# A change to a kernel

A Trainium2 kernel in Tile for eight cores. Each change is traced through the code before it is run; then its result is given, and at the end why.

## The inputs

From the reference program:

~~~python
kernel_name = 'mk_adaln_ffn_d2_seqx_r8_296993'
~~~

The reference program's inputs, by name, type and shape, before any split over the cores:

~~~text
x: bfloat16 [32, 32, 512]
cond_128: bfloat16 [32, 128]
fside_S_0: bfloat16 [32]
L0_cond_weight: bfloat16 [32, 8, 9]
L0_cond_c_weight: bfloat16 [32, 128]
L0_ffn_w_gate: bfloat16 [8, 170, 64]
L0_ffn_w_up: bfloat16 [8, 170, 64]
L0_ffn_w_down: bfloat16 [8, 64, 170]
L1_cond_W0: bfloat16 [128, 128]
L1_cond_b0: bfloat16 [128]
L1_cond_W1: bfloat16 [128, 128]
L1_cond_b1: bfloat16 [128]
L1_cond_W2: bfloat16 [128, 8]
L1_cond_b2: bfloat16 [8]
L1_cond_weight: bfloat16 [8, 32, 32, 1]
L1_cond_bias_k: bfloat16 [8, 32]
L1_ffn_gate_w: bfloat16 [32, 512]
L1_ffn_expert_w: bfloat16 [32, 512, 512]
L1_ffn_expert_b: bfloat16 [32, 512]
~~~

## The kernel

This version passes the check below.

~~~python
import numpy as np
import ml_dtypes
from concourse import bass, mybir
from concourse.kernels.custom_comms.operand import get_peer_info
from concourse.libnrt import PhysicalAddress
F32 = mybir.dt.float32
BF = mybir.dt.bfloat16
U32 = mybir.dt.uint32
I32 = mybir.dt.int32
AF = mybir.ActivationFunctionType
ALU = mybir.AluOpType
AX = mybir.AxisListType
ET = mybir.EngineType
GROUPS = [list(range(8))]
CAP = 32
NW = 8 * 170 * 64
def input_shard_spec():
    ax = ("core_a", "core_b", "hbm")
    pair = ("core_a", "core_b")
    return {
        "x": (ax, None, None),
        "cond_128": (ax, None),
        "L0_ffn_w_gate": (pair, "hbm", None),
        "L0_ffn_w_up": (pair, "hbm", None),
        "L0_ffn_w_down": (pair, None, "hbm"),
    }
def _signs():
    tr = [(1, 2, 3), (1, 4, 5), (1, 7, 6), (2, 4, 6), (2, 5, 7), (3, 4, 7), (3, 6, 5)]
    s = np.zeros((8, 8), np.float32)
    s[0, :] = 1.0
    for i in range(1, 8):
        s[i, i] = 1.0
        s[i, 0] = -1.0
    for a, b, c in tr:
        for p, q, r in ((a, b, c), (b, c, a), (c, a, b)):
            s[q, r] = 1.0
            s[p, r] = -1.0
    return s
S = _signs()
def _variants():
    out = []
    for a in range(4):
        pats, idx = [], []
        for k in range(8):
            p = (S[2 * a, k], S[2 * a + 1, k])
            if p not in pats:
                pats.append(p)
            idx.append(pats.index(p))
        out.append((pats, idx))
    return out
VAR = _variants()
_COLS = {}
def _pack(name, parts):
    at, cols = 0, []
    for n, v in parts.items():
        v = np.asarray(v, np.float32)
        _COLS[n] = (name, at, at + v.shape[1])
        at += v.shape[1]
        cols.append(v)
    return np.concatenate(cols, 1).astype(ml_dtypes.bfloat16)
def _consts():
    p = np.arange(128)
    sg = np.zeros((128, 16))
    for a in range(4):
        for v, (s0, s1) in enumerate(VAR[a][0]):
            sg[:64, a * 4 + v] = s0
            sg[64:, a * 4 + v] = s1
    second = {
        "sgn": sg,
        "pm": np.broadcast_to(np.array([-1.0, 1.0, -1.0, 1.0])[None, :], (128, 4)),
        "m32": p[:, None] // 32 == np.arange(4)[None, :],
        "dI": p[:, None] % 32 == np.arange(32)[None, :],
        "io0": np.broadcast_to(np.arange(0, 32)[None, :], (128, 32)),
        "io1": np.broadcast_to(np.arange(1, 33)[None, :], (128, 32)),
    }
    third = {"krep": np.arange(8)[:, None] == np.arange(256)[None, :] // 32}
    return _pack("c2", second), _pack("c3", third)
def _down_blocks(i, kap):
    j0 = i & 1
    want = [(j0, S[i, 2 * kap]), (1 - j0, S[i, 2 * kap + 1])]
    have = [(0, 1), (1, 1), (0, -1), (1, -1), (0, 1), (1, 1), (0, -1)]
    for f in range(7):
        for l in range(f + 1, 7):
            if have[f] == want[0] and have[l] == want[1]:
                return f, l + 1, l - f
    raise AssertionError
def kernel(tc, ins, outs):
    nc = tc.nc
    out = outs[0]
    V, A, G, T, SY = nc.vector, nc.scalar, nc.gpsimd, nc.tensor, nc.sync
    c2, c3 = _consts()
    t2 = nc.inline_tensor(c2, name="consts2")
    t3 = nc.inline_tensor(c3, name="consts3")
    tz = nc.inline_tensor(np.zeros((128, 3584), ml_dtypes.bfloat16), name="zeros")
    with tc.sbuf_pool(name="sb", bufs=1) as sb, tc.psum_pool(name="ps", bufs=8) as ps:
        def pt(shape=(128, 512), dt=F32):
            return ps.tile(list(shape), dt, name="pt", tag="pt")
        def ptb():
            return pt((128, 1024), BF)
        def st(shape, dt=BF, name=None):
            return sb.tile(list(shape), dt, name=name)
        C2 = st([128, c2.shape[1]], name="C2")
        C3 = st([8, c3.shape[1]], name="C3")
        tiles = {"c2": C2, "c3": C3}
        K = {n: tiles[w][:, a:b] for n, (w, a, b) in _COLS.items()}
        wgu = st([85, 2, 3, 64], name="wgu")
        wd = st([128, 85], name="wd")
        xp = st([128, 520], name="xp")
        wcv = st([8, 32, 9], name="wcv")
        cd = st([4, 128], name="cd")
        ccw = st([32, 128], name="ccw")
        fs = st([1, 32], name="fs")
        W0 = st([128, 128], name="W0")
        W1 = st([128, 128], name="W1")
        W2 = st([128, 8], name="W2")
        b0 = st([1, 128], name="b0")
        b1 = st([1, 128], name="b1")
        b2 = st([1, 8], name="b2")
        wc = st([128, 2, 32], name="wc")
        bk = st([8, 32], name="bk")
        gw = st([32, 512], name="gw")
        eb = st([32, 512], name="eb")
        SY.dma_start(out=wgu[:, 0, 0:2, :], in_=ins["L0_ffn_w_gate"].rearrange("j o d -> o j d"))
        A.dma_start(out=wgu[:, 1, 0:2, :], in_=ins["L0_ffn_w_up"].rearrange("j o d -> o j d"))
        SY.dma_start(out=wd[:], in_=ins["L0_ffn_w_down"].rearrange("j d h -> (j d) h"))
        A.dma_start(out=wcv[:], in_=ins["L0_cond_weight"].rearrange("o c t -> c o t"))
        SY.dma_start(out=cd[:], in_=ins["cond_128"][:, :])
        ew = [st([128, 4, 512], name=f"ew{e}") for e in range(4)]
        pid = SY.partition_id()
        def load_ew(e, d0, d1):
            SY.dma_start(
                out=ew[e][:, :, d0:d1],
                in_=ins["L1_ffn_expert_w"][bass.ds(pid * 4 + e, 1), :, d0:d1].rearrange("e (c p) d -> p (e c) d", p=128),
            )
        load_ew(0, 0, 256)
        SY.dma_start(out=C2[:], in_=t2[:, :])
        SY.dma_start(out=W0[:], in_=ins["L1_cond_W0"][:, :])
        SY.dma_start(out=W1[:], in_=ins["L1_cond_W1"][:, :])
        SY.dma_start(out=W2[:], in_=ins["L1_cond_W2"][:, :])
        SY.dma_start(out=b2[:], in_=ins["L1_cond_b2"][:].unsqueeze(0))
        SY.dma_start(out=C3[:], in_=t3[:, :])
        SY.dma_start(out=bk[:], in_=ins["L1_cond_bias_k"][:, :])
        SY.dma_start(out=wc[:], in_=ins["L1_cond_weight"].rearrange("(h k) o i u -> (k o) h (i u)", h=2))
        SY.dma_start(out=gw[:], in_=ins["L1_ffn_gate_w"][:, :])
        SY.dma_start(out=eb[:], in_=ins["L1_ffn_expert_b"][:, :])
        D = st([128, 8, 448], name="D")
        SY.dma_start(out=D[85:128].rearrange("p r f -> p (r f)"), in_=tz[0:43, :])
        every = [st([128, 7, 256], name=f"every{i}") for i in range(2)]
        for i in range(2):
            SY.dma_start(out=every[i][:].rearrange("p r f -> p (r f)"), in_=tz[:, 0:1792])
        onest = st([128, 128], name="onest")
        G.memset(onest[:], 1.0)
        masks = {}
        def mask(name, rows, src, pattern, op, base, mult):
            if name not in masks:
                masks[name] = st([rows, 128], name=name)
            G.affine_select(
                out=masks[name][:], in_=src, pattern=pattern, compare_op=op, fill=0.0, base=base, channel_multiplier=mult
            )
            K[name] = masks[name][:]
        mask("ident", 128, onest[:], [[1, 128]], ALU.is_equal, 0, -1)
        mask("rep8", 8, onest[0:8, :], [[0, 16], [1, 8]], ALU.is_equal, 0, -1)
        mask("m8", 128, onest[:], [[-8, 16], [0, 8]], ALU.is_ge, 0, 1)
        mask("m8", 128, K["m8"], [[8, 16], [0, 8]], ALU.is_ge, 7, -1)
        mask("tri", 128, onest[:], [[1, 128]], ALU.is_ge, 0, -1)
        with tc.manual_schedule(engines={ET.PE, ET.Activation, ET.DVE}):
            _body(tc, nc, ins, out, locals())
def _body(tc, nc, ins, out, env):
    V, A, G, T, SY = nc.vector, nc.scalar, nc.gpsimd, nc.tensor, nc.sync
    sb, st, pt, ptb, K = env["sb"], env["st"], env["pt"], env["ptb"], env["K"]
    ident, iot0, iot1 = K["ident"], K["io0"], K["io1"]
    wgu, wd, xp, wcv = env["wgu"], env["wd"], env["xp"], env["wcv"]
    cd, ccw, fs, W0, W1, W2 = (env[n] for n in ("cd", "ccw", "fs", "W0", "W1", "W2"))
    b0, b1, b2, wc, bk, gw, eb, ew = (env[n] for n in ("b0", "b1", "b2", "wc", "bk", "gw", "eb", "ew"))
    every = env["every"]
    warm = st([128, 512], name="warm")
    V.memset(warm[:], 0.0)
    halves = st([128, 128], F32, name="halves")
    V.memset(halves[:], 0.5 / NW)
    acc = st([128, 3], F32, name="acc")
    V.memset(acc[:], 0.0)
    ones = env["onest"][:]
    hT, D = st([128, 8, 2, 128], name="hT"), env["D"]
    V.memset(hT[64:128].rearrange("p k q f -> p (k q f)").bitcast(F32), 0.0)
    V.memset(xp[:, 0:4], 0.0)
    V.memset(xp[:, 516:520], 0.0)
    dum = st([128, 2], F32, name="dum")
    A.activation(dum[:, 0:1], halves[:, 0:1], AF.Gelu)
    A.dma_start(out=xp[:, 4:516], in_=ins["x"].rearrange("n c l -> (n c) l"))
    def busy(n):
        p = pt()
        for _ in range(n):
            T.matmul(p[:], lhsT=warm[:, 0:128], rhs=warm[:], start=True, stop=True)
    busy(8)
    for m in range(2):
        V.tensor_reduce(
            acc[0:85, m : m + 1], wgu[:, m, 0:2, :].rearrange("p j d -> p (j d)"), axis=AX.X, op=ALU.add, apply_absolute_value=True
        )
    V.tensor_reduce(acc[:, 2:3], wd[:], axis=AX.X, op=ALU.add, apply_absolute_value=True)
    accs = st([128, 8, 3], F32, name="accs")
    with tc.collective(replica_groups=GROUPS, shared_outs=[accs[:]], sems=1) as cc:
        inc = cc.remote_dma_broadcast_einops(accs[:], acc[:], remote_sem=cc.sems[0], repeat="R p f -> S p R f")
        cc.wait_inc(cc.sems[0], inc, acquire=[accs[:]])
    G.dma_start(out=b0[:], in_=ins["L1_cond_b0"][:].unsqueeze(0))
    G.dma_start(out=b1[:], in_=ins["L1_cond_b1"][:].unsqueeze(0))
    wt = st([128, 9, 128], name="wt")
    wr = st([128, 8, 128], name="wr")
    wv = wcv[:].rearrange("c o t -> c t o")
    def conv_w(t0, n):
        p = pt()
        T.matmul(
            p[:, 0 : n * 128],
            lhsT=K["rep8"][0:8, :],
            rhs=wv[:, t0 : t0 + n, :].unsqueeze(2).to_broadcast([8, n, 4, 32]),
            start=True,
            stop=True,
        )
        return p[:, 0 : n * 128]
    def blocks(eng, t0, n, src):
        eng.tensor_tensor(
            wt[:, t0 : t0 + n, :],
            src,
            K["m8"].unsqueeze(1).to_broadcast([128, n, 128]),
            ALU.mult,
        )
    A.copy(wgu[:, :, 2, :], wgu[:, :, 0, :])
    A.dma_start(out=ccw[:], in_=ins["L0_cond_c_weight"][:, :])
    A.dma_start(out=fs[:], in_=ins["fside_S_0"][:].unsqueeze(0))
    p = ptb()
    pv = p[:, 0 : 4 * 86].rearrange("p (g c) -> p g c", c=86)
    for m in range(2):
        for par in range(2):
            T.transpose(
                pv[:, m * 2 + par, 0:85], wgu[:, m, par : par + 2, :].rearrange("p j d -> p (j d)"), ident[0:85, 0:85]
            )
    ur = st([128, 2, 170], name="ur")
    A.copy(ur[:].rearrange("p m (g c) -> p (m g) c", c=85), pv[:, :, 0:85])
    psum = pt()
    T.matmul(psum[:, 0:24], lhsT=halves[:], rhs=accs[:].rearrange("p r f -> p (r f)"), start=True, stop=True)
    p = ptb()
    T.transpose(p[:, 0:4], cd[:], ident[0:4, 0:4])
    T.transpose(p[:, 4:36], ccw[:], ident[0:32, 0:32])
    cT = st([128, 36], name="cT")
    A.copy(cT[:], p[:, 0:36])
    cr = st([128, 4, 32], name="cr")
    G.tensor_tensor(
        cr[:],
        cT[:, 0:4].unsqueeze(2).to_broadcast([128, 4, 32]),
        cT[:, 4:36].unsqueeze(1).to_broadcast([128, 4, 32]),
        ALU.mult,
    )
    G.tensor_tensor(cr[0:1], cr[0:1], fs[:].unsqueeze(1).to_broadcast([1, 4, 32]), ALU.add)
    A.copy(wr[:, 0:4, :].rearrange("p t f -> p (t f)"), conv_w(0, 4))
    s2 = st([128, 3], F32, name="s2")
    ns2 = st([128, 3], F32, name="ns2")
    sums = psum[:, 0:24].rearrange("p (r f) -> p f r", f=3)
    V.tensor_reduce(s2[:], sums, axis=AX.X, op=ALU.add)
    V.tensor_reduce(ns2[:], sums, axis=AX.X, op=ALU.add, negate=True)
    w4 = conv_w(4, 4)
    w8 = conv_w(8, 1)
    hi = st([128, 2, 170], name="hi")
    us = [st([128, 170], name=f"us{m}") for m in range(2)]
    U = st([128, 8, 340], name="U")
    for m in range(2):
        V.tensor_scalar(hi[:, m], ur[:, m], s2[:, m : m + 1], None, ALU.is_gt)
    for m in range(2):
        V.scalar_tensor_tensor(us[m][:], ur[:, m], ns2[:, m : m + 1], hi[:, m], ALU.is_lt, ALU.subtract)
    with tc.collective(replica_groups=GROUPS, shared_outs=[U[:]], sems=2) as cc:
        incs = [
            cc.remote_dma_broadcast_einops(
                U[:, :, m * 170 : m * 170 + 170], us[m][:], remote_sem=cc.sems[m], repeat="R p f -> S p R f"
            )
            for m in range(2)
        ]
        for m in range(2):
            cc.wait_inc(cc.sems[m], incs[m], acquire=[U[:, :, m * 170 : m * 170 + 170]])
    pdr = ptb()
    T.transpose(pdr[0:85, 0:128], wd[:], ident)
    xs = st([128, 4, 4, 128], name="xs")
    crf = cr[:].rearrange("p n c -> p (n c)")
    def variants(a, v0):
        nv = min(len(VAR[a][0]) - v0, 2)
        V.tensor_tensor(
            xs[:, a, v0 : v0 + nv, :],
            pcv[a][:, 0:128].unsqueeze(1).to_broadcast([128, nv, 128]),
            K["sgn"][:, a * 4 + v0 : a * 4 + v0 + nv].unsqueeze(2).to_broadcast([128, nv, 128]),
            ALU.mult,
        )
    def taps(a, t0, t1):
        for t in range(t0, t1):
            T.matmul(
                pcv[a][:, 0:128], lhsT=xp[:, a * 128 + t : a * 128 + t + 128], rhs=wt[:, t, :], start=(t == 0), stop=False
            )
    WT = [st([128, 4, 512], name=f"WT{e}") for e in range(4)]
    def expert_t(e, c2, p=None, k0=0, k1=8):
        p = ptb() if p is None else p
        for k in range(k0, k1):
            c, oc = divmod(k, 4)
            T.transpose(
                p[:, k * 128 : k * 128 + 128], ew[e][:, oc, (c2 * 2 + c) * 128 : (c2 * 2 + c + 1) * 128], ident
            )
        return e, c2, p
    def expert_c(held, eng):
        e, c2, p = held
        dst = WT[e][:, c2 * 2 : c2 * 2 + 2, :].rearrange("p c f -> p (c f)")
        if eng is A:
            A.copy(dst, p[:])
        else:
            eng.tensor_copy(dst, p[:])
    held = expert_t(0, 0)
    p = pt()
    T.matmul(p[:, 0:4], lhsT=W0[:], rhs=cT[:, 0:4], start=True, stop=False)
    T.matmul(p[:, 0:4], lhsT=b0[:], rhs=ones[0:1, 0:4], start=False, stop=True)
    h1 = st([128, 4], name="h1")
    A.copy(wr[:, 4:8, :].rearrange("p t f -> p (t f)"), w4)
    A.activation(h1[:], p[:, 0:4], AF.Gelu)
    expert_c(held, A)
    blocks(V, 0, 4, wr[:, 0:4, :])
    blocks(V, 4, 4, wr[:, 4:8, :])
    blocks(V, 8, 1, w8.unsqueeze(1))
    pcv = [pt() for _ in range(4)]
    for a in range(4):
        taps(a, 0, 4)
    p = pt()
    T.matmul(p[:, 0:4], lhsT=W1[:], rhs=h1[:], start=True, stop=False)
    T.matmul(p[:, 0:4], lhsT=b1[:], rhs=ones[0:1, 0:4], start=False, stop=True)
    h2 = st([128, 4], name="h2")
    A.activation(h2[:], p[:, 0:4], AF.Gelu)
    A.activation(dum[:, 1:2], halves[:, 0:1], AF.Silu)
    dr = st([85, 128], name="dr")
    A.copy(dr[:], pdr[0:85, 0:128])
    for a in range(4):
        taps(a, 4, 9)
        T.matmul(pcv[a][:, 0:128], lhsT=ones, rhs=crf, start=False, stop=True)
        variants(a, 0)
    nsg = st([128, 1], F32, name="nsg")
    fin = st([128, 1], F32, name="fin")
    V.tensor_scalar(nsg[:], s2[:, 0:1], -2.0, None, ALU.mult)
    for a in range(1, 4):
        variants(a, 2)
    h = st([128, 8, 2, 85], name="h")
    U5 = U[:].rearrange("p (b h) (m q o) -> p b h q m o", h=2, m=2, q=2)
    def gate_up(k, between=None):
        p = pt()
        for a in range(4):
            if a == 3 and between:
                between()
            m = (2 * a) ^ k
            T.matmul(
                p[:, 0:340],
                lhsT=xs[:, a, VAR[a][1][k], :],
                rhs=U5[:, m // 2, :, m % 2],
                start=(a == 0),
                stop=(a == 3),
            )
        p4 = p[:, 0:340].rearrange("p (h m o) -> p h m o", h=2, m=2)
        sl = sb.tile([128, 2, 85], F32, name="sl", tag="sl", bufs=3)
        A.activation(sl[:], p4[:, :, 0, :], AF.Silu, scale=nsg[:, 0:1])
        V.tensor_tensor(h[:, k], p4[:, :, 1, :], sl[:], ALU.mult)
    def h_t(k):
        p = ptb()
        for q in range(2):
            T.transpose(p[0:85, q * 128 : (q + 1) * 128], h[:, k, q, :], ident)
        dst = hT[0:85, k, :, :].rearrange("p q f -> p (q f)")
        if k % 2 == 0:
            A.copy(dst, p[0:85, 0:256])
        else:
            V.tensor_copy(dst, p[0:85, 0:256])
    gT = st([128, 4, 32], name="gT")
    p, pgt = pt(), ptb()
    def small():
        for c in range(4):
            T.transpose(pgt[:, c * 32 : c * 32 + 32], gw[:, c * 128 : (c + 1) * 128], ident[0:32, 0:32])
        T.matmul(p[0:4, 0:8], lhsT=h2[:], rhs=W2[:], start=True, stop=False)
        T.matmul(p[0:4, 0:8], lhsT=ones[0:1, 0:4], rhs=b2[:], start=False, stop=True)
    gate_up(0, small)
    sv = st([4, 4], F32, name="sv")
    zt = st([4, 8], F32, name="zt")
    rz = st([4, 8], F32, name="rz")
    sm = st([4, 8], F32, name="sm")
    V.tensor_reduce(sv[:, 0:1], p[0:4, 0:8], axis=AX.X, op=ALU.max, negate=True)
    V.tensor_scalar(zt[:], p[0:4, 0:8], sv[:, 0:1], None, ALU.add)
    A.activation(zt[:], zt[:], AF.Tanh, scale=0.5)
    hd = st([85, 128], name="hd")
    td = st([85, 128], name="td")
    ds = st([85, 512], name="ds")
    V.tensor_scalar(hd[:], dr[:], s2[0:85, 2:3], None, ALU.is_gt)
    gate_up(1)
    V.scalar_tensor_tensor(td[:], dr[:], ns2[0:85, 2:3], hd[:], ALU.is_lt, ALU.subtract)
    G.tensor_tensor(
        ds[:].rearrange("p (v f) -> p v f", v=4),
        td[:].unsqueeze(1).to_broadcast([85, 4, 128]),
        K["pm"][0:85, :].unsqueeze(2).to_broadcast([85, 4, 128]),
        ALU.mult,
    )
    V.scalar_tensor_tensor(fin[:], s2[:, 1:2], -4.0, s2[:, 2:3], ALU.mult, ALU.mult)
    with tc.collective(replica_groups=GROUPS, shared_outs=[D[0:85]], sems=1) as cc:
        inc = cc.remote_dma_broadcast_einops(D[0:85], ds[:, 0:448], remote_sem=cc.sems[0], repeat="R p f -> S p R f")
        cc.wait_inc(cc.sems[0], inc, acquire=[D[0:85]])
    for e in range(4):
        d0 = 0 if e else 256
        G.tensor_copy(ew[e][0:1, 0, d0 : d0 + 1], D[0:1, 0, 0:1])
        env["load_ew"](e, d0, 512)
    V.tensor_scalar(rz[:], zt[:], -1.0, 1.0, ALU.mult, ALU.add)
    V.reciprocal(rz[:], rz[:])
    gate_up(2)
    h_t(0)
    V.scalar_tensor_tensor(sm[:], zt[:], 1.0, rz[:], ALU.add, ALU.mult)
    V.tensor_reduce(sv[:, 1:2], sm[:], axis=AX.X, op=ALU.add)
    gate_up(3)
    h_t(1)
    V.reciprocal(sv[:, 2:3], sv[:, 1:2])
    V.tensor_copy(gT[:].rearrange("p c e -> p (c e)"), pgt[:, 0:128])
    att = st([4, 8], name="att")
    V.tensor_scalar(att[:], sm[:], sv[:, 2:3], None, ALU.mult)
    gate_up(4)
    h_t(2)
    gate_up(5)
    h_t(3)
    p = ptb()
    T.transpose(p[0:8, 0:4], att[:], ident[0:4, 0:4])
    attT = st([8, 4], name="attT")
    V.tensor_copy(attT[:], p[0:8, 0:4])
    R = st([8, 4, 32], name="R")
    V.tensor_tensor(
        R[:],
        attT[:].unsqueeze(2).to_broadcast([8, 4, 32]),
        bk[:].unsqueeze(1).to_broadcast([8, 4, 32]),
        ALU.mult,
    )
    Rm = R[:].rearrange("p n o -> p (n o)")
    gate_up(6)
    h_t(4)
    gate_up(7)
    h_t(5)
    pk = pt()
    for hf in range(2):
        T.matmul(pk[:, hf * 4 : hf * 4 + 4], lhsT=K["krep"][:, hf * 128 : hf * 128 + 128], rhs=attT[:], start=True, stop=True)
    pab = pk[:, 128:129]
    T.matmul(pab, lhsT=Rm, rhs=ones[0:8, 0:1], start=True, stop=True)
    ab = st([128, 1], F32, name="ab")
    E = st([128, 8, 32], name="E")
    V.tensor_tensor(
        E[:],
        pk[:, 0:8].unsqueeze(2).to_broadcast([128, 8, 32]),
        K["dI"].unsqueeze(1).to_broadcast([128, 8, 32]),
        ALU.mult,
    )
    V.tensor_copy(ab[:], pab)
    D4 = D[:].rearrange("p (b h) (v f) -> p b h v f", h=2, v=7)
    accd = [pt() for _ in range(4)]
    def down(kap, i):
        f, l, stp = _down_blocks(i, kap)
        for q in range(2):
            T.matmul(
                accd[kap][:, 0:128],
                lhsT=hT[:, i, q, :],
                rhs=D4[:, (i >> 1) ^ kap, q, f:l:stp, :],
                start=(i == 0 and q == 0),
                stop=(i == 7 and q == 1),
            )
    for i in range(4):
        down(0, i)
    h_t(6)
    for i in range(4):
        down(1, i)
    for i in range(4, 6):
        down(0, i)
    h_t(7)
    pagg = pk[:, 64:96]
    for hf in range(2):
        T.matmul(
            pagg,
            lhsT=E[:, hf * 4 : hf * 4 + 4, :].rearrange("p n o -> p (n o)"),
            rhs=wc[:, hf, :],
            start=(hf == 0),
            stop=(hf == 1),
        )
    BT = st([128, 4, 32], name="BT")
    V.tensor_tensor(
        BT[:],
        pagg.unsqueeze(1).to_broadcast([128, 4, 32]),
        K["m32"].unsqueeze(2).to_broadcast([128, 4, 32]),
        ALU.mult,
    )
    for i in range(4, 6):
        down(1, i)
    down(0, 6)
    down(1, 6)
    down(0, 7)
    down(1, 7)
    pgt = ptb()
    T.transpose(pgt[:, 128:256], BT[:].rearrange("p n i -> p (n i)"), ident)
    B = st([128, 128], name="B")
    V.tensor_copy(B[:], pgt[:, 128:256])
    Bm = B[:]
    x1 = st([128, 512], F32, name="x1")
    y1 = st([128, 512], F32, name="y1")
    x1b = st([128, 512], name="x1b")
    x2T = st([128, 4, 128], name="x2T")
    x2 = st([128, 512], name="x2")
    pms = [pt() for _ in range(3)]
    p2 = pt()
    for b, n in enumerate((256, 128, 128)):
        T.matmul(pms[b][:, 0:n], lhsT=ones[0:8, :], rhs=Rm.unsqueeze(1).to_broadcast([8, n // 128, 128]), start=True, stop=True)
    def resid(c):
        cs = slice(c * 128, c * 128 + 128)
        V.scalar_tensor_tensor(x1b[:, cs], accd[c][:, 0:128], fin[:, 0:1], xp[:, 4 + c * 128 : 132 + c * 128], ALU.mult, ALU.add)
    def mix(c):
        cs = slice(c * 128, c * 128 + 128)
        b, o = (0, c * 128) if c < 2 else (c - 1, 0)
        T.matmul(pms[b][:, o : o + 128], lhsT=x1b[:, cs], rhs=Bm, start=False, stop=True, skip_group_check=True)
        if c == 1:
            A.copy(x2T[:, 0:2].rearrange("p c f -> p (c f)"), pms[0][:, 0:256])
        elif c > 1:
            A.copy(x2T[:, c], pms[b][:, 0:128])
    def rest(c):
        cs = slice(c * 128, c * 128 + 128)
        A.activation(y1[:, cs], accd[c][:, 0:128], AF.Copy, scale=fin[:, 0:1])
        G.tensor_tensor(x1[:, cs], y1[:, cs], xp[:, 4 + c * 128 : 132 + c * 128], ALU.add)
    resid(0)
    resid(1)
    for i in range(8):
        down(2, i)
    mix(0)
    mix(1)
    rest(0)
    rest(1)
    resid(2)
    for i in range(8):
        down(3, i)
    mix(2)
    resid(3)
    rest(2)
    T.matmul(p2[:, 0:384], lhsT=Bm, rhs=x1b[:, 0:384], start=True, stop=True)
    p0 = ptb()
    expert_t(0, 1, p0, 0, 5)
    mix(3)
    pl = pt()
    for c in range(4):
        if c == 3:
            held = expert_t(0, 1, p0, 5)
            p0 = ptb()
            expert_t(1, 0, p0, 0, 4)
        T.matmul(pl[:, 0:32], lhsT=x2T[:, c, :], rhs=gT[:, c, :], start=(c == 0), stop=(c == 3))
    T.matmul(p2[:, 384:512], lhsT=Bm, rhs=x1b[:, 384:512], start=True, stop=True, skip_group_check=True)
    expert_c(held, A)
    A.activation(x2[:], p2[:], AF.Identity, bias=ab[:, 0:1])
    expert_c(expert_t(1, 0, p0, 4), A)
    rest(3)
    mx = st([128, 8], F32, name="mx")
    mi = st([128, 8], U32, name="mi")
    V.max(mx[:], pl[:, 0:32])
    V.max_index(mi[:], mx[:], pl[:, 0:32])
    oe = st([128, 2, 32], name="oe")
    V.tensor_tensor(
        oe[:],
        iot0.unsqueeze(1).to_broadcast([128, 2, 32]),
        mi[:, 0:2].unsqueeze(2).to_broadcast([128, 2, 32]),
        ALU.is_equal,
    )
    p0 = ptb()
    expert_t(1, 1, p0)
    pp = pt()
    T.matmul(pp[:, 0:32], lhsT=K["tri"], rhs=oe[:, 0, :], start=True, stop=False)
    T.matmul(pp[:, 0:32], lhsT=K["tri"], rhs=oe[:, 1, :], start=False, stop=True)
    held = [(1, 1, p0), expert_t(2, 0)]
    p0 = ptb()
    expert_t(2, 1, p0, 0, 8)
    msk = st([128, 32], name="msk")
    V.tensor_tensor(msk[:], oe[:, 0, :], oe[:, 1, :], ALU.add)
    pos = st([128, 32], name="pos")
    V.tensor_tensor(pos[:], pp[:, 0:32], msk[:], ALU.mult)
    P = st([128, 2, 8, 2, CAP], name="P")
    posv = pos[:].rearrange("p (s h e) -> p h s e", h=2, e=2)
    def slots(eng, hf):
        eng.tensor_tensor(
            P[:, hf],
            iot1.unsqueeze(1).unsqueeze(1).to_broadcast([128, 8, 2, CAP]),
            posv[:, hf].unsqueeze(3).to_broadcast([128, 8, 2, CAP]),
            ALU.is_equal,
        )
    kmx = st([128, 8], F32, name="kmx")
    slots(V, 0)
    G.tensor_tensor(
        P[:, 1],
        iot1.unsqueeze(1).unsqueeze(1).to_broadcast([128, 8, 2, CAP]),
        posv[:, 1].unsqueeze(3).to_broadcast([128, 8, 2, CAP]),
        ALU.subtract,
    )
    V.max(kmx[:], pp[:, 0:32])
    expert_c(held[0], V)
    XS = [[st([128, 8, 2, 64], name=f"XS{i}{k}") for k in range(2)] for i in range(2)]
    XG = [[st([128, 8, 128], name=f"XG{i}{k}") for k in range(2)] for i in range(2)]
    p3 = ptb()
    expert_t(3, 0, p3, 0, 2)
    pg = [pt() for _ in range(4)]
    def gather_part(hf, c, q, s0, s1, eng):
        T.matmul(
            q,
            lhsT=x2[:, c * 128 : (c + 1) * 128],
            rhs=P[:, hf, s0:s1].rearrange("p s e q -> p (s e q)"),
            start=True,
            stop=True,
        )
        src = q.rearrange("p (s f) -> p s f", f=64)
        if eng is V:
            V.tensor_copy(XS[hf][c // 2][:, s0:s1, c % 2, :], src)
        else:
            A.copy(XS[hf][c // 2][:, s0:s1, c % 2, :], src)
    def gather(hf, c, eng):
        gather_part(hf, c, pg[c][:], 0, 8, eng)
    def send(hf):
        outs = [g[:] for g in XG[hf]]
        with tc.collective(replica_groups=GROUPS, shared_outs=outs, sems=2) as cc:
            incs = [
                cc.remote_dma_broadcast_einops(
                    g, x[:].rearrange("p s c f -> p s (c f)"), remote_sem=cc.sems[k], rearrange="R P S F -> S P R F"
                )
                for k, (g, x) in enumerate(zip(outs, XS[hf]))
            ]
            for k, g in enumerate(outs):
                cc.wait_inc(cc.sems[k], incs[k], acquire=[g])
    gather(0, 0, V)
    gather(0, 1, A)
    V.tensor_scalar(P[:, 1], P[:, 1], 0.0, None, ALU.is_equal)
    gather(0, 2, A)
    gather_part(0, 3, pg[3][:, 0:256], 0, 4, A)
    gather_part(0, 3, pp[:, 256:512], 4, 8, V)
    send(0)
    expert_c(held[1], A)
    expert_c((2, 1, p0), V)
    expert_c(expert_t(3, 0, p3, 2), V)
    spare = pt(), ptb()
    over = int(np.float32(CAP + 1).view(np.int32))
    flag = nc.values_load(kmx[127:128, 0:1].bitcast(I32), engines={ET.PE, ET.Activation, ET.DVE, ET.SP})
    with tc.If(flag >= over):
        _overflow(tc, nc, ins, env, spare, x1, x2T, oe, mx, msk, pos)
    XR = st([128, 2, 4, 4, 8, 16], name="XR")
    def relay(hf, c, g0=0, g1=4):
        k = c % 2 * 64
        src = XG[hf][c // 2][:, :, k + g0 * 16 : k + g1 * 16]
        V.tensor_copy(XR[:, hf, c, g0:g1], src.rearrange("p r (g s) -> p g r s", s=16))
    gather(1, 0, A)
    relay(0, 0, 0, 1)
    relay(0, 0, 1, 4)
    relay(0, 1)
    gather(1, 1, V)
    gather(1, 2, A)
    gather(1, 3, A)
    send(1)
    held = expert_t(3, 1)
    def ffn(pf, hf, g, c, c0, n):
        T.matmul(
            pf[:, 0:n],
            lhsT=XR[:, hf, c, g].rearrange("p r s -> p (r s)"),
            rhs=WT[hf * 2 + g // 2][:, c, c0 : c0 + n],
            start=(c == 0),
            stop=(c == 3),
        )
    YA = st([128, 4, 512], name="YA")
    parts = ((0, 256), (256, 128), (384, 128))
    YB = [st([128, 4, n], name=f"YB{i}") for i, (_, n) in enumerate(parts)]
    Z = st([128, 8, 512], name="Z")
    PT = st([128, 8, 128], name="PT")
    cwT = st([32, 128], name="cwT")
    pa = [pt() for _ in range(4)]
    for c in range(4):
        if c > 1:
            relay(0, c)
        for g in range(4):
            ffn(pa[g], 0, g, c, 0, 512)
    cwt = _weights(nc, st, oe, mx, "")
    Pw = st([128, 8, 2, 2, CAP], name="Pw")
    cwv = cwt[:].rearrange("p (s h e) -> p h s e", h=2, e=2)
    for hf in range(2):
        G.tensor_tensor(Pw[:, :, hf], P[:, hf], cwv[:, hf].unsqueeze(3).to_broadcast([128, 8, 2, CAP]), ALU.mult)
    expert_c(held, A)
    for c in range(4):
        relay(1, c)
    for g in range(4):
        if g % 2 == 1:
            A.copy(YA[:, g, :], pa[g][:])
        else:
            V.tensor_copy(YA[:, g, :], pa[g][:])
    for i, (c0, n) in enumerate(parts):
        if i == 1:
            p = ptb()
            T.transpose(p[0:32, 0:128], cwt[:], ident)
            V.tensor_copy(cwT[:], p[0:32, 0:128])
            p = ptb()
            for c in range(8):
                T.transpose(p[:, c * 128 : (c + 1) * 128], Pw[:, c].rearrange("p h e q -> p (h e q)"), ident)
            A.copy(PT[:, 0:4].rearrange("p c f -> p (c f)"), p[:, 0:512])
            V.tensor_copy(PT[:, 4:8].rearrange("p c f -> p (c f)"), p[:, 512:1024])
        for g in range(4):
            p = pt()
            for c in range(4):
                ffn(p, 1, g, c, c0, n)
            if g % 2 == 0:
                A.copy(YB[i][:, g, :], p[:, 0:n])
            else:
                V.tensor_copy(YB[i][:, g, :], p[:, 0:n])
    ret = "R (S s) g f -> S (g s) R f"
    zs = [Z[0:64]] + [Z[64:128, :, c0 : c0 + n] for c0, n in parts]
    with tc.collective(replica_groups=GROUPS, shared_outs=[Z[:]], sems=4) as cc:
        incs = [
            cc.remote_dma_broadcast_einops(z, y[:], remote_sem=cc.sems[i], rearrange=ret)
            for i, (z, y) in enumerate(zip(zs, [YA] + YB))
        ]
        for i, z in enumerate(zs):
            cc.wait_inc(cc.sems[i], incs[i], acquire=[z])
    pc = [pt() for _ in parts]
    res = [st([128, 256], name=f"res{i}") for i in range(2)]
    for q, (c0, n) in zip(pc[:2], parts):
        T.matmul(q[:, 0:n], lhsT=cwT[:], rhs=eb[:, c0 : c0 + n], start=True, stop=False)
    for i, (c0, n) in enumerate(parts):
        o = c0 % 256
        q = pc[i][:, 0:n]
        if i == 2:
            T.matmul(q, lhsT=cwT[:], rhs=eb[:, c0 : c0 + n], start=True, stop=False)
        for c in range(8):
            T.matmul(q, lhsT=PT[:, c, :], rhs=Z[:, c, c0 : c0 + n], start=False, stop=(c == 7))
        V.tensor_tensor(res[c0 // 256][:, o : o + n], q, x1[:, c0 : c0 + n], ALU.add)
    with tc.collective(
        replica_groups=GROUPS, shared_outs=[every[0][:], every[1][:]], sems=2, alternate_barrier_sems=True
    ) as cc:
        for arm in tc.SwitchCoreId([ET.Pool], n=512):
            chip = _chip(arm)
            if arm.logical % 8:
                peer = get_peer_info(arm.pa, chip[0])
                for i in range(2):
                    cc.remote_dma(
                        every[i][:, arm.logical % 8 - 1, :],
                        res[i][:],
                        remote_sem=cc.sems[i],
                        pid=peer.peer_pid,
                        routing_id=peer.peer_routing_id,
                        dma_engine_mask=peer.peer_dma_mask,
                    )
            else:
                total = sum(get_peer_info(pa, chip[0]).peer_dma_mask.bit_count() for pa in chip[1:])
                cc.wait_entry_barrier(synchronizes=[every[0][:], every[1][:]])
                for i in range(2):
                    cc.wait_inc(cc.sems[i], total, acquire=[every[i][:]])
    ov = out.rearrange("(r n) c l -> (n c) r l", r=8)
    for i in range(2):
        hs = slice(i * 256, i * 256 + 256)
        A.dma_start(out=ov[:, 0, hs], in_=res[i][:])
        SY.dma_start(out=ov[:, 1:8, hs], in_=every[i][:])
def _chip(arm):
    mine = [PhysicalAddress(arm.pa.node_id, arm.pa.rid, pnc) for pnc in range(8)]
    mine.sort(key=lambda pa: pa.to_logical())
    assert [pa.to_logical() for pa in mine] == [arm.logical - arm.logical % 8 + r for r in range(8)]
    return mine
def _weights(nc, st, oe, mx, name):
    V, A = nc.vector, nc.scalar
    df = st([128, 4], F32, name="df" + name)
    cwt = st([128, 32], name="cwt" + name)
    tw = st([128, 32], name="tw" + name)
    V.tensor_tensor(df[:, 0:1], mx[:, 0:1], mx[:, 1:2], ALU.subtract)
    A.activation(df[:, 1:2], df[:, 0:1], AF.Tanh, scale=0.5)
    V.tensor_scalar(df[:, 2:3], df[:, 1:2], 0.5, 0.5, ALU.mult, ALU.add)
    V.tensor_scalar(df[:, 3:4], df[:, 1:2], -0.5, 0.5, ALU.mult, ALU.add)
    V.tensor_scalar(tw[:], oe[:, 0, :], df[:, 2:3], None, ALU.mult)
    V.scalar_tensor_tensor(cwt[:], oe[:, 1, :], df[:, 3:4], tw[:], ALU.mult, ALU.add)
    return cwt
def _overflow(tc, nc, ins, env, spare, x1, x2T, oe, mx, msk, pos):
    V, A, T, SY = nc.vector, nc.scalar, nc.tensor, nc.sync
    sb, st, pt, ptb, K = env["sb"], env["st"], env["pt"], env["ptb"], env["K"]
    pf, pb = spare
    T.matmul(pf[:, 0:32], lhsT=env["onest"][:], rhs=msk[:], start=True, stop=True)
    key = st([128, 32], F32, name="key")
    V.scalar_tensor_tensor(key[:], pf[:, 0:32], 32.0, K["io0"], ALU.mult, ALU.add)
    kmx = st([128, 8], F32, name="kmxo")
    kix = st([128, 8], U32, name="kix")
    V.max(kmx[:], key[:])
    V.max_index(kix[:], kmx[:], key[:])
    cwt = _weights(nc, st, oe, mx, "o")
    left = st([128, 32], F32, name="left")
    V.scalar_tensor_tensor(left[:], pos[:], float(CAP) + 0.5, cwt[:], ALU.is_gt, ALU.mult)
    kif = st([128, 8], F32, name="kif")
    V.tensor_copy(kif[:], kix[:])
    sel = st([128, 32], F32, name="sel")
    wj = st([128, 1], F32, name="wj")
    we = st([128, 4, 512], name="we")
    weT = st([128, 4, 512], name="weT")
    key_over = int(np.float32(32 * (CAP + 1)).view(np.int32))
    def expert(j):
        e = nc.values_load(kix[0:1, j : j + 1], engines={ET.SP}, min_val=0, max_val=31)
        SY.dma_start(
            out=we[:], in_=ins["L1_ffn_expert_w"][bass.ds(e, 1), :, :].rearrange("e (c p) d -> p (e c) d", p=128)
        )
        V.tensor_scalar(sel[:], K["io0"], kif[:, j : j + 1], None, ALU.is_equal)
        V.tensor_tensor(sel[:], sel[:], left[:], ALU.mult)
        V.tensor_reduce(wj[:], sel[:], axis=AX.X, op=ALU.add)
        for c2 in range(2):
            for c in range(2):
                for oc in range(4):
                    o = c * 512 + oc * 128
                    T.transpose(pb[:, o : o + 128], we[:, oc, (c2 * 2 + c) * 128 : (c2 * 2 + c + 1) * 128], K["ident"])
            A.copy(weT[:, c2 * 2 : c2 * 2 + 2, :].rearrange("p c f -> p (c f)"), pb[:])
        for c in range(4):
            T.matmul(pf[:], lhsT=x2T[:, c, :], rhs=weT[:, c, :], start=(c == 0), stop=(c == 3))
        V.scalar_tensor_tensor(x1[:], pf[:], wj[:, 0:1], x1[:], ALU.mult, ALU.add)
    def chain(j):
        expert(j)
        if j + 1 < 256 // (CAP + 1):
            more = nc.values_load(kmx[0:1, j + 1 : j + 2].bitcast(I32), engines={ET.PE, ET.Activation, ET.DVE, ET.SP})
            with tc.If(more >= key_over):
                chain(j + 1)
    chain(0)
~~~

## The check

Each version is built for the chip and then run in the instruction-level simulator with its race detector on. The run must end, and the outputs must be finite and agree with the reference within bounds. A version can fail by a data race, a semaphore race, a deadlock, NaN or inf, wrong values, a read of memory that it has not written, or a refusal by the build. The simulator fills memory that was never written with NaN and refuses most reads of bytes that still belong to an earlier tile. Tile gives a tile its slot at its first write; tiles of one tag take their slots in the order in which the code first writes them, while other ready work may be reordered; a deadlock over slots is found when the kernel is built.

## Change 1, to the kernel above

~~~diff
--- before.py
+++ after.py
@@ -300,13 +300,14 @@
                 p[:, k * 128 : k * 128 + 128], ew[e][:, oc, (c2 * 2 + c) * 128 : (c2 * 2 + c + 1) * 128], ident
             )
         return e, c2, p
-    def expert_c(held, eng):
+    def expert_c(held, eng, c0=0, c1=2):
         e, c2, p = held
-        dst = WT[e][:, c2 * 2 : c2 * 2 + 2, :].rearrange("p c f -> p (c f)")
+        dst = WT[e][:, c2 * 2 + c0 : c2 * 2 + c1, :].rearrange("p c f -> p (c f)")
+        src = p[:, c0 * 512 : c1 * 512]
         if eng is A:
-            A.copy(dst, p[:])
+            A.copy(dst, src)
         else:
-            eng.tensor_copy(dst, p[:])
+            eng.tensor_copy(dst, src)
     held = expert_t(0, 0)
     p = pt()
     T.matmul(p[:, 0:4], lhsT=W0[:], rhs=cT[:, 0:4], start=True, stop=False)
@@ -547,7 +548,6 @@
     expert_c(held, A)
     A.activation(x2[:], p2[:], AF.Identity, bias=ab[:, 0:1])
     expert_c(expert_t(1, 0, p0, 4), A)
-    rest(3)
     mx = st([128, 8], F32, name="mx")
     mi = st([128, 8], U32, name="mi")
     V.max(mx[:], pl[:, 0:32])
@@ -621,6 +621,7 @@
             ]
             for k, g in enumerate(outs):
                 cc.wait_inc(cc.sems[k], incs[k], acquire=[g])
+    expert_c(held[1], A, 0, 1)
     gather(0, 0, V)
     gather(0, 1, A)
     V.tensor_scalar(P[:, 1], P[:, 1], 0.0, None, ALU.is_equal)
@@ -628,7 +629,8 @@
     gather_part(0, 3, pg[3][:, 0:256], 0, 4, A)
     gather_part(0, 3, pp[:, 256:512], 4, 8, V)
     send(0)
-    expert_c(held[1], A)
+    expert_c(held[1], A, 1, 2)
+    rest(3)
     expert_c((2, 1, p0), V)
     expert_c(expert_t(3, 0, p3, 2), V)
     spare = pt(), ptb()
~~~

### Trace

1. Diff, hunk by hunk.
- `expert_c` gains `c0=0, c1=2`. Destination `WT[e][:, c2*2+c0 : c2*2+c1, :]`, source `p[:, c0*512 : c1*512]`.
- `rest(3)` leaves its place after `expert_c(expert_t(1, 0, p0, 4), A)`. It reads `accd[3]` (tag "pt") and writes `y1` and `x1` columns 384:512.
- `expert_c(held[1], A, 0, 1)` is added before `gather(0, 0, V)`.
- After `send(0)`, the full copy becomes `expert_c(held[1], A, 1, 2)`, followed by `rest(3)`.

2. Does the split copy cover the same bytes? `held[1]` is `(2, 0, p)`. The first call copies p[:, 0:512] to WT[2][:, 0:1, :], 512 elements. The second copies p[:, 512:1024] to WT[2][:, 1:2, :]. Together they are the old copy, and calls using the defaults get 0:1024 as before. ACT reads bf16 PSUM and writes SBUF, which the Trainium skill's PSUM page permits. The 1024 source columns come from `expert_t(2, 0)` with k 0..7, placed before both halves.

3. Does the later `rest(3)` break `x1`? Its readers are the `_overflow` update and the final `res` add. Both follow `rest(3)` in the code, since `tc.If(flag >= over)` comes after `spare`. `fin` and `xp` are not rewritten between the old and new places. The x1 values stay right.

4. What of the PSUM lifetime of `accd[3]`? The pool is `bufs=8`, and `pt()` and `ptb()` both use tag "pt". `pt((128,512), F32)` is 2048 bytes, and `ptb` is 1024 × 2 = 2048 bytes. Each tile is one bank, eight slots in all. The last reader of `accd[3]` was `rest(3)` before the (1,1) tile; now it is `rest(3)` after `send(0)`. The tile therefore holds a slot across every allocation in between.

5. Count the live tiles at the first write of each `pg`. Released by then, in order:
- accd[0..2] by their `rest` calls.
- pms[0..2] by the x2T copies.
- p2 by the `x2` activation.
- (0,1) and (1,0) by `expert_c` on A.
- pl by `V.max_index`.
- (1,1) by `expert_c(held[0], V)`.

Still held:
- accd[3], until the moved `rest(3)`.
- pp, until `gather_part(0, 3, pp[:, 256:512], 4, 8, V)`.
- (2,0), until `expert_c(held[1], A, 1, 2)`.
- (2,1), until `expert_c((2, 1, p0), V)`.
- p3 for (3,0), first written by `expert_t(3, 0, p3, 0, 2)`, until its copy after `send(0)`.

That is five slots.

6. Run the gathers. `gather(0, 0, V)` first-writes pg[0]: six. `gather(0, 1, A)` writes pg[1]: seven. `gather(0, 2, A)` writes pg[2]: eight. `gather_part(0, 3, pg[3][:, 0:256], 0, 4, A)` needs a ninth slot.

7. Could pg[0] have been released after its copy? `gather(1, 0, A)` uses `pg[0][:]` again, and likewise gather(1, 1..3) use pg[1..3], so all four stay live past `send(0)`. Could pp be free? Its second matmul and V copy follow the pg[3] matmul on PE. Could the early half copy free (2,0)? Columns 512:1024 are still read by the later half.

8. Can the scheduler move `rest(3)` up? `_body` runs under `tc.manual_schedule(engines={ET.PE, ET.Activation, ET.DVE})`, so ACT keeps code order. The ACT queue holds the pg[3] copy into XS, then the second half of (2,0), then the activation of `rest(3)`. The Trainium skill also describes the ScalarE queue as strict FIFO.

9. The cycle: the pg[3] matmul waits for a slot. Every one of the eight holders is released only by work after that matmul or after its ACT copy. In particular, accd[3] waits for `rest(3)`, which stands behind the pg[3] copy on ACT, which waits for the matmul.

10. Does the old order agree with this count? There accd[3] is gone, so the holders are pp, (2,0), (2,1), p3 and four pg tiles: exactly eight. The old code fits with no spare slot, and the change adds one.

11. Weighing: the half copies are sound and the x1 values are sound. The extended life of accd[3] needs nine of eight slots on every schedule, and a slot deadlock is found at build, before any run. The forecast is a deadlock.

Verdict before the run: it deadlocks (chance of passing: 3 in 100).

### Result

The version deadlocked.

~~~text
concourse.bass_interp.DeadlockException: Deadlock detected!
Tile pt_675 (needed by I-684, InstMatmult from kernel.py::599) is waiting for a slot of tag 'pt' (without tag= or offset=, a tile's tag is its name) of pool 'ps' (bufs=8); all of that tag's slots are held by pt_477, pt_630, pt_633, pt_642, pt_669, pt_672, pt_673, pt_674.
If the tiles on a line above must be live at the same time, raise bufs= for their tag or give some of them another tag.
Core 0, ins I-685, InstTensorCopy from kernel.py::610 deadlocked waiting for instruction I-684, InstMatmult from kernel.py::599 to complete in instruction I-685
Core 0, ins I-686, InstMatmult from kernel.py::599 deadlocked waiting for instruction I-684, InstMatmult from kernel.py::599 to start in instruction I-686
Core 0, ins I-687, InstTensorCopy from kernel.py::608 deadlocked waiting for instruction I-686, InstMatmult from kernel.py::599 to complete in instruction I-687
Core 0, ins I-691, InstRemoteDMABroadcastHostgenTriggerAnt from kernel.py::617 deadlocked waiting for instruction I-685, InstTensorCopy from kernel.py::610 to complete in instruction I-691
Core 0, ins I-691, InstRemoteDMABroadcastHostgenTriggerAnt from kernel.py::617 deadlocked waiting for instruction I-687, InstTensorCopy from kernel.py::608 to complete in instruction I-691
Core 0, ins I-692, InstRemoteWaitInc from kernel.py::623 deadlocked waiting for instruction I-691, InstRemoteDMABroadcastHostgenTriggerAnt from kernel.py::617 to start in instruction I-692
Core 0, ins I-693, InstRemoteWaitInc from kernel.py::623 deadlocked waiting for instruction I-691, InstRemoteDMABroadcastHostgenTriggerAnt from kernel.py::617 to complete in instruction I-693
Core 0, ins I-693, InstRemoteWaitInc from kernel.py::623 deadlocked waiting for instruction I-692, InstRemoteWaitInc from kernel.py::623 to start in instruction I-693
[cut]
~~~

## Trying a fix

Step 9 of the trace found this fault. The message's `pt_675` is `pg[3]`, wanted by `I-684` with all eight slots held; `pt_477` is likely `accd[3]`, freed only by the moved `rest(3)`. A repair must place that read ahead of the `pg[3]` matmul and its ACT copy.

~~~diff
--- before.py
+++ after.py
@@ -627,9 +627,9 @@
     V.tensor_scalar(P[:, 1], P[:, 1], 0.0, None, ALU.is_equal)
     gather(0, 2, A)
+    rest(3)
     gather_part(0, 3, pg[3][:, 0:256], 0, 4, A)
     gather_part(0, 3, pp[:, 256:512], 4, 8, V)
     send(0)
     expert_c(held[1], A, 1, 2)
-    rest(3)
     expert_c((2, 1, p0), V)
     expert_c(expert_t(3, 0, p3, 2), V)
~~~

At `pg[2]` the holders are `accd[3]`, `pp`, the three expert tiles and three `pg` tiles: exactly eight. `rest(3)` then waits on ACT only for earlier copies and frees `accd[3]`, so `pg[3]` gets the eighth slot. Later counts equal those of the passing kernel, and `x1` is still complete before the `If`. The half copies cover the old bytes. The remaining risk is a second fault that the build stop hid, which seems small. Chance of passing: 94 in 100.

The patched version passed the check.

The run confirms that an early read of `accd[3]` clears the deadlock, with the patched version not run on a chip. The patch cures the fault and keeps the split copy and part of the delay, giving up the place after `send(0)`. "A repair must place that read ahead" is too strong: copying both halves of the (2,0) tile before `pg[3]` would free a slot too, by the count.

## Why change 1 failed

The deciding rule comes from the check's description, the code and the message: a tile takes its slot at its first write, and a tag with `bufs=8` gives a ninth tile nothing until a holder has had its last read or write. Before the change, `rest(3)` stood before `mx`, so `accd[3]` had left its slot before `pg[3]` was written, and the live count there was exactly eight.

On a chip. The build stops while the instructions are being ordered, so no program exists and nothing reaches a chip.

The trace in hindsight. The real cause was reached: the count of five older holders and three `pg` tiles in steps 5 and 6 agrees with the message. Two details are false, and neither changes the count. Step 5 lists the releases as in order, but the (0,1) copy stands before the `x2` activation in the code, and `pms[0]` is copied out before `rest(0)`. Step 7 calls the gather's write to `pp` its second matmul; it is the third, after the two with `K["tri"]`. Step 8 rested on the name `manual_schedule` for code order on ACT. Of PE, ACT and DVE, the printed waits show code order on PE alone, where I-686 waits for I-684 to start; I-685 waits for I-684 to complete because it reads `pg[3]`. The result settles step 2 as well: the half copies remain in the patched version, which passed. Step 10's count of exactly eight in the old order agrees with that version building.

To carry over. When the last reader of a pool tile moves later in an engine's fixed order, count the live tiles of its tag at every first write it now spans, and check whether that reader stands behind work waiting for the slot.
